# A change to a kernel

A Trainium2 kernel in raw Bass. Each change is traced through the code before it is run; then its result is given, and at the end why.

## The inputs

From the reference program:

~~~python
kernel_name = 'mk_hybrid_d1_jaxref_r4_9bca28'
~~~

The reference program's inputs, by name, type and shape:

~~~text
L0_attn_a_x: float32 [8, 1024, 256]
L0_attn_a_Wq: float32 [256, 256]
L0_attn_a_Wk: float32 [64, 256]
L0_attn_a_Wv: float32 [64, 256]
L0_attn_a_Wo: float32 [256, 256]
L0_attn_a_E: float32 [255, 16]
L0_attn_b_wq: float32 [256, 256]
L0_attn_b_bq: float32 [256]
L0_attn_b_wk: float32 [256, 256]
L0_attn_b_bk: float32 [256]
L0_attn_b_wv: float32 [256, 256]
L0_attn_b_bv: float32 [256]
L0_attn_b_wo: float32 [256, 256]
L0_attn_b_bo: float32 [256]
L0_ffn_w_router: float32 [256, 32]
L0_ffn_w_gate: float32 [32, 256, 256]
L0_ffn_w_up: float32 [32, 256, 256]
L0_ffn_w_down: float32 [32, 256, 256]
~~~

## The kernel

This version passes the check below. Parts that the changes do not touch are left out, as marked.

~~~python
from contextlib import ExitStack
import concourse.bass as bass
from concourse import mybir
F32 = mybir.dt.float32
BF16 = mybir.dt.bfloat16
F32R = mybir.dt.float32r
I32 = mybir.dt.int32
U32 = mybir.dt.uint32
ALU = mybir.AluOpType
ACT = mybir.ActivationFunctionType
AX = mybir.AxisListType
P = 128
B, T, D = 8, 1024, 256
N = B * T
NT = N // P
H, HD = 16, 16
# ... lines 17 to 25 left out
KT = T // P
# ... lines 27 to 30 left out
HALF = T // 2
STEPS = 16
BODY = 4
MOVES = 8
def semaphores(nc, names, **rings):
# ... lines 36 to 39 left out
    for name, n in rings.items():
# ... lines 41 to 50 left out
def wait(eng, sem, count):
    if not isinstance(count, int) or count > 0:
        eng.wait_ge(sem, count)
# ... lines 54 to 101 left out
        last = nc.vector.bn_stats(stats[:, t, :], xc[:, t, :])
# ... lines 103 to 105 left out
        last = nc.vector.bn_aggr(mv[:, t, :], stats[:, t, :])
# ... lines 107 to 117 left out
        last = nc.vector.tensor_scalar(xn[:, t, :], xc[:, t, :], mv[:, t, 0:1], rstd[:, 2, t:t + 1],
                                       ALU.subtract, ALU.mult)
    last.then_inc(s["xn_ready"], 1)
def project(nc, kind, x_dram, X, w, Q, K, V, ident, clear=None, tail=None, turned_w=None, ahead=None):
    A = kind == "A"
# ... lines 123 to 125 left out
    s, give_back = semaphores(nc, "w_in bias_in stat var dev rec shift xn_ready turned xt_ready mm v_mm q1 r1"
                   " v_ready bias_row bias_mm bias_col ones passed combined"
                   " raw_in raw_turned raw_copied e_copied e_diff e_high e_low e_placed preset", x_in=2, parts_out=4, v_out=2)
    with ExitStack() as ctx:
# ... lines 130 to 134 left out
        if A:
# ... lines 136 to 138 left out
            later, rel, qs, ks = ahead
# ... lines 140 to 158 left out
        one = sb("one", [1, 1])
# ... lines 160 to 165 left out
        def bias_loads(sp):
            if A:
                sp.dma_start(brow[0:1, 0, 0:HD], w["E"][0:1, :]).then_inc(s["bias_in"], 16)
                sp.dma_start(brow[0:1, 1, 0:HD], w["E"][NREL - 1:NREL, :]).then_inc(s["bias_in"], 16)
            else:
                sp.dma_start(brow[0:1, 0, :], w["bq"].rearrange("(a n) -> a n", a=1)).then_inc(s["bias_in"], 16)
                sp.dma_start(brow[0:1, 1, :], w["bk"].rearrange("(a n) -> a n", a=1)).then_inc(s["bias_in"], 16)
                sp.dma_start(bv[:, :], w["bv"].rearrange("(a n) -> a n", a=1).broadcast_to([P, nv])).then_inc(s["w_in"], 16)
        def bias_columns(dve):
            nc.vector.memset(one[:, :], 1.0)
            nc.vector.memset(vs[:, :, :, :, :, :], 1.0).then_inc(s["ones"], 1)
            dve.wait_ge(s["bias_in"], 32)
# ... lines 178 to 197 left out
        def chunks(eng, stages, loop=True):
            def body(i):
                for j in (0, 1):
                    for lag, step in stages:
                        k = j + lag
                        if not isinstance(i, int) or 0 <= 2 * i + k < 2 * B:
                            step(2 * i + k, k % 2, i + k // 2)
# ... lines 205 to 213 left out
        with nc.Block() as block:
            @block.sync
            def _(sp):
                def load(c, half, b):
                    wait_apart(sp, s, s["xn_ready"], c - 1)
                    sp.dma_start(xin[:, half, :, :],
                                 x_dram[b, half * HALF:(half + 1) * HALF, :]
                                 .rearrange("(t p) d -> p t d", p=P)).then_inc(s["x_in"][half], 16)
                def store(c, half, b):
# ... lines 223 to 227 left out
                    tok = slice(half * HALF, (half + 1) * HALF)
# ... lines 229 to 244 left out
                if A:
                    sp.wait_ge(s["e_low"], 1)
                    for p in range(2):
                        for at, part in enumerate((0, 1, 0)):
                            row = 64 * p + at * HD
                            sp.dma_start(rel[row:row + HD, :].bitcast(F32),
# ... lines 251 to 260 left out
            def _(dve):
# ... lines 262 to 269 left out
                def combine_chunk(c, half, b):
# ... lines 271 to 273 left out
                    for t in range(CT):
                        row = X[:, c * CT + t, :]
                        last = nc.vector.scalar_tensor_tensor(out=row, in0=yt[:, half, t, :], scalar=gate[:, c * CT + t:c * CT + t + 1],
                                                              in1=row, op0=ALU.mult, op1=ALU.add)
# ... lines 278 to 288 left out
                def split(c, half, b):
# ... lines 290 to 305 left out
                    for m, (prod, rows, col) in enumerate(tensors):
                        dve.wait_ge(s["q1"], M * c + (M if A and m > 1 else m + 1))
                        first, second = parts[0:rows, m, 0, :].bitcast(F32), parts[0:rows, m, 1, :]
                        if col is None:
                            last = nc.vector.tensor_tensor(second, pR[prod][0:rows, :], first, ALU.subtract)
                        else:
                            last = nc.vector.scalar_tensor_tensor(out=second, in0=pR[prod][0:rows, :], scalar=bcol[0:rows, col:col + 1],
# ... lines 313 to 317 left out
            def _(act):
# ... lines 319 to 325 left out
                def first_parts(first, past):
                    def step(c, half, b):
                        for m in range(first, past):
                            prod, rows, col = tensors[m]
                            act.wait_ge(s["mm"], len(products) * c + (prod + 1))
                            wait(act, s["parts_out"][m], (2 * b + half) * (32 if A and m > 1 else 16))
                            if col is None:
                                last = nc.scalar.copy(parts[0:rows, m, 0, :], pR[prod][0:rows, :])
                            else:
                                last = nc.scalar.activation(parts[0:rows, m, 0, :], pR[prod][0:rows, :], ACT.Identity,
                                                            bias=bcol[0:rows, col:col + 1])
                            last.then_inc(s["q1"], 1)
                    return step
                def normalize(c, half, b):
                    act.wait_ge(s["shift"], c + 1)
                    wait(act, s["turned"], c - 1)
                    for t in range(CT):
                        last = nc.scalar.activation(xn[:, half, t, :], X[:, c * CT + t, :], ACT.Identity,
                                                    bias=rstd[:, 0, t:t + 1], scale=rstd[:, 2, t:t + 1])
# ... lines 345 to 364 left out
            def _(pool):
# ... lines 366 to 373 left out
                if A:
                    nc.gpsimd.memset(ks[:, :, :, :].bitcast(F32), 1.0)
                    nc.gpsimd.memset(qs[:, :, :, :].bitcast(F32), 0.0).then_inc(s["preset"], 1)
# ... lines 377 to 380 left out
            def _(pe):
# ... lines 382 to 399 left out
                def products_of(first, past):
                    def step(c, half, b):
                        wait(pe, s["r1"], M * c)
                        for k in range(first, past):
                            wT, at, rows = products[k]
                            for d in range(2):
                                last = nc.tensor.matmul(pR[k][0:rows, :], wT[:, d, at:at + rows],
                                                        xT[:, half, d, :], start=(d == 0), stop=(d == 1))
                            last.then_inc(s["mm"], 1)
                    return step
# ... lines 410 to 415 left out
                            last = nc.tensor.transpose(pw[:, n % 2, half, :], raws[k][:, a, half * P:(half + 1) * P], ident[:, :])
                        last.then_inc(s["raw_turned"], 1)
                    n = len(slabs)
                    pe.wait_ge(s["raw_copied"], n - 1)
                    nc.tensor.transpose(pw[0:HD, n % 2, 0, :], eraw[:, 0, :], ident[:, :])
                    nc.tensor.transpose(pw[0:HD, n % 2, 1, 0:NREL - P], eraw[0:NREL - P, 1, :],
                                        ident[0:NREL - P, 0:NREL - P]).then_inc(s["raw_turned"], 1)
                chunks(pe, [(0, multiply), (0, products_of(0, 2)), (1, turn), (0, products_of(2, len(products)))])
    give_back()
WIN = KT
WINDOWS = UNITS * WIN
K2 = 3 * HD
KZ = 62
K2M = KZ + 2
NREL2 = NREL - 1
HEADS = (0, 2, 1, 3)
LEAD_MAX = 13
LEAD_REL = 20
LEAD_TURN = 5
BANDS = 3
BIASES = 8
SUMS = 2 * 2 * HG * HALF // P
LAST = UNITS // BODY - 1
def windows(stages):
    for k in range(-3 * WIN - 1, WINDOWS + 2 * WIN):
        for ahead, every, step in stages:
            if 0 <= k + ahead < WINDOWS and (k + ahead) % every == 0:
                step(k + ahead)
def ring_places(A):
# ... lines 445 to 453 stand in the diff
    return OV.rearrange("i q j (h r) t -> i r (q j h) t", h=HG)[body, HD].rearrange("n (a t) -> n a t", t=SUMS)
def inverse_of(RD, body):
    return RD[body].rearrange("q h (a t) -> (q h a) t", t=SUMS)
def attend(nc, kind, Q, K, V, OV, RD, qs, ks, rel, RR, MD, identF, residual=None, clear=None):
    A = kind == "A"
    names = "pe_full pe_free max_full max_free nm_ready ms_hi ms_ready md_out probs_used ot_copied sums_in inverted rd_out bias_row"
    rings = dict(qs_in=BODY, m_in=BODY, ks_in=3, v_in=2, od_out=2)
    if A:
        names, rings = names + " far_max tail_ready band_ready", dict(rings, rel_out=4, bias_in=BIASES)
    s, give_back = semaphores(nc, names, **rings)
    NV = 1 if A else HG
    RING, MAXRING, PARTS = (4, 3, 2) if A else (3, 4, 1)
    at_ring = ring_places(A)
    with ExitStack() as ctx:
        def sb(name, shape, dt=F32):
            return ctx.enter_context(nc.sbuf_tensor(f"{kind}a_{name}", shape, dt))
        def psum(name, shape):
            return ctx.enter_context(nc.psum_tensor(f"{kind}a_{name}", shape, F32))
        vals = sb("vals", [P, 2, KT, NV, VW])
        probs = sb("probs", [P, 2, HG, HALF])
        osb = sb("osb", [P, 2, HALF])
        sums, inv = sb("sums", [P, 2, SUMS]), sb("inv", [P, 2, SUMS])
        bo = sb("bo", [P, D]) if residual else None
        nm = sb("nm", [P, 2, HG * 4])
        ms = sb("ms", [P, 2, HG * 4], F32R)
        mT = sb("mT", [2 * HG * 4, P], F32R)
        if A:
            mpart = sb("mpart", [P, 2, HG * 4, 3])
            relsb = sb("relsb", [P, 4, 2, REL])
            bias = sb("bias", [P, BIASES, 2, 3 * P])
            near = sb("near", [P, BANDS, HG, 4, 3 * P])
        pE = psum("pE", [P, RING, HALF])
        pM = psum("pM", [P, MAXRING, HALF])
        pO = psum("pO", [P, HALF])
        def place(g):
            u, w = divmod(g, WIN)
            return u, w, (u // 4, (u // 2) % 2, u % 2)
        def window(block):
# ... lines 492 to 504 stand in the diff
            @block.sync
            def _(sp):
                def load_queries(g):
                    u, _, (body, jj, qh) = place(g)
                    if u >= BODY:
                        sp.wait_ge(s["pe_full"], at_ring["s", WIN * (u - BODY + 1) - 1, 3] + 1)
                    src = Q.rearrange("i s (d a p) t -> i p s d a t", d=HD, p=2)
                    for p in range(2):
                        for at, part in enumerate((0, 0, 1)):
                            row = 64 * p + at * HD
                            sp.dma_start(qs[row:row + HD, u % BODY, :, :].bitcast(F32),
                                         src[body, p, part, :, 2 * jj:2 * jj + 2, qh * HALF:(qh + 1) * HALF]
                                         ).then_inc(s["qs_in"][u % BODY], 16)
                def load_keys(g):
                    u, _, (body, jj, _) = place(g)
                    if u == 0:
                        return
                    if u >= 6:
                        sp.wait_ge(s["pe_full"], at_ring["s", WIN * (u - 4) - 1, 3] + 1)
                    slot = (u // 2) % 3
                    for p in range(2):
                        for at, part in enumerate((0, 1, 0)):
                            row = 64 * p + at * HD
                            sp.dma_start(ks[row:row + HD, slot, :, :].bitcast(F32),
                                         keys_of(body, part, jj, p)).then_inc(s["ks_in"][slot], 16)
                def load_values(g):
                    u, _, (body, jj, _) = place(g)
                    wait(sp, s["probs_used"], WIN * (u - 2))
                    sp.dma_start(vals[:, jj, :, :, :].rearrange("p k h c -> p (k h c)"),
                                 V[body, :, jj, :, :].rearrange("p k c -> p (k c)")).then_inc(s["v_in"][jj], 16)
                def store_relative(g):
                    sp.wait_ge(s["tail_ready"], g + 1)
                    sp.dma_start(RR[(g // WIN) % 2, 2 * (g % WIN):2 * (g % WIN) + 2, :, P + 1:P + 1 + REL]
                                 .rearrange("q p c -> p q c"), relsb[:, g % 4, :, :]).then_inc(s["rel_out"][g % 4], 16)
# ... lines 539 to 546 stand in the diff
                    sp.dma_start(bias[:, g % BIASES, :, :], src).then_inc(s["bias_in"][g % BIASES], 16)
                def store_max(g):
                    u = g // WIN
                    sp.wait_ge(s["pe_free"], at_ring["t", u] + 1)
                    sp.dma_start(MD[u % BODY], mT[:, :].bitcast(F32)).then_inc(s["md_out"], 16)
                def load_max(g):
                    u = g // WIN
                    sp.wait_ge(s["md_out"], 16 * (u + 1))
                    src = MD.rearrange("b (s a p r) q -> b p s a r q", s=2, a=2, p=2)
                    for p in range(2):
                        row = 64 * p + KZ
                        sp.dma_start(qs[row:row + 2, u % BODY, :, :].bitcast(F32).rearrange("s a (r q) -> s a r q", q=P),
                                     src[u % BODY, p]).then_inc(s["m_in"][u % BODY], 16)
                def store_out(g):
                    u, _, (body, jj, qh) = place(g)
                    sp.wait_ge(s["ot_copied"], u + 1)
                    sp.dma_start(OV[body, qh, jj], osb[:, u % 2, :]).then_inc(s["od_out"][u % 2], 16)
                def load_sums(g):
                    body = g // (BODY * WIN)
                    if body == LAST:
                        return
                    for k in range(2):
                        sp.wait_ge(s["od_out"][k], 16 * BODY // 2 * (body + 1))
                    sp.dma_start(sums[:, body % 2, :], sums_of(OV, body)).then_inc(s["sums_in"], 16)
                def store_inverse(g):
                    body = g // (BODY * WIN)
                    if body == LAST:
                        return
                    sp.wait_ge(s["inverted"], body + 1)
                    sp.dma_start(inverse_of(RD, body),
                                 inv[:, body % 2, :]).then_inc(s["rd_out"], 16)
                def clear_rows(g):
                    zeros, zeroed, buf = clear
                    part = g // (UNITS * WIN // (2 * B))
# ... lines 581 to 585 left out
                windows([(24, WIN, load_queries), (20, 2 * WIN, load_keys), (14, 2 * WIN, load_values)]
                        + ([(LEAD_REL - 1, 1, store_relative), (LEAD_REL - 3, 1, load_relative)] if A else [])
                        + [(LEAD_TURN - 1, WIN, store_max), (LEAD_TURN - 2, WIN, load_max), (-WIN - 2, WIN, store_out),
                           (-BODY * WIN - 5, BODY * WIN, load_sums), (-BODY * WIN - 11, BODY * WIN, store_inverse)]
                        + ([(0, UNITS * WIN // (2 * B), clear_rows)] if clear else []))
# ... lines 591 to 596 left out
            def _(pe):
                def scores(n):
                    def step(g):
                        u, w, (_, _, qh) = place(g)
                        h, row = HEADS[n], 64 * (HEADS[n] % 2)
                        if w == 0 and n == 0:
                            pe.wait_ge(s["m_in"][u % BODY], 32 * (u // BODY + 1))
                        wait(pe, s["pe_free"], at_ring["s", g, n] - RING + 1)
                        out = pE[:, at_ring["s", g, n] % RING, :]
                        keys = ks[row:row + K2M, (u // 2) % 3]
                        if not A:
                            nc.tensor.matmul(out, keys[:, h // 2, w * P:(w + 1) * P], qs[row:row + K2M, u % BODY, h // 2, :],
                                             start=True, stop=True).then_inc(s["pe_full"], 1)
                            return
                        left = [b for b in range(4) if 4 * qh + b >= w + 2]
                        right = [b for b in range(4) if 4 * qh + b <= w - 2]
                        for v, blocks in ((0, left), (1, right)):
                            if blocks:
                                cols = slice(blocks[0] * P, (blocks[-1] + 1) * P)
                                last = nc.tensor.matmul(out[:, cols], keys[:, v, w * P:(w + 1) * P],
                                                        qs[row:row + K2M, u % BODY, h // 2, cols], start=True, stop=True)
                        if len(left) + len(right) == 4:
                            last.then_inc(s["pe_full"], 1)
                    return step
                def near_scores(n):
                    def step(g):
                        u, w, (_, _, qh) = place(g)
                        blocks = [b for b in range(4) if abs(w - 4 * qh - b) <= 1]
                        if w == 0 and n == 0:
                            pe.wait_ge(s["band_ready"], 2 * (u + 1))
                        for b in blocks:
                            r = w - 4 * qh - b
                            last = nc.tensor.transpose(pE[:, at_ring["s", g, n] % RING, b * P:(b + 1) * P],
                                                       near[:, u % BANDS, HEADS[n], b, (r + 1) * P:(r + 2) * P], identF[:, :])
                        if blocks:
                            last.then_inc(s["pe_full"], 1)
                    return step
                def maximum(odd, half):
                    def step(g):
                        u, w, (_, _, qh) = place(g)
                        h, qb, row = 2 * (w // 4) + odd, w % 4, 64 * odd
                        bank = 2 * reduced(u, h, qb) // PARTS - 2 + half
                        out = pM[:, bank % MAXRING, :]
                        if w == 0 and odd and half == 0:
                            pe.wait_ge(s["qs_in"][u % BODY], 96 * (u // BODY + 1))
                            if u % 2 == 0:
                                pe.wait_ge(s["ks_in"][(u // 2) % 3], 96 * (u // 6 + 1))
                        if A:
                            wait(pe, s["max_free"], bank - MAXRING + 1)
                        elif half == 0:
                            wait(pe, s["max_free"], (bank - MAXRING) // 2 + 1)
                        query = qs[row:row + KZ, u % BODY, h // 2, qb * P:(qb + 1) * P]
                        keys = ks[row:row + KZ, (u // 2) % 3]
                        if not A:
                            last = nc.tensor.matmul(out, query, keys[:, h // 2, half * HALF:(half + 1) * HALF],
                                                    start=True, stop=True)
                        else:
                            q = 4 * qh + qb
                            runs, col = [], 0
                            for v, first, n in ((1, q + 2, KT - q - 2), (0, 0, min(q + 2, KT))):
                                while n > 0:
                                    m = min(n, 4 - col % 4)
                                    runs.append((col, v, first, m))
                                    col, first, n = col + m, first + m, n - m
                            for c, v, first, m in runs:
                                if c // 4 == half:
                                    last = nc.tensor.matmul(out[:, (c % 4) * P:(c % 4 + m) * P], query,
                                                            keys[:, v, first * P:(first + m) * P], start=True, stop=True)
# ... lines 665 to 681 stand in the diff
                        if w == 0:
                            if u % 2 == 0:
                                pe.wait_ge(s["v_in"][jj], 16 * (u // 4 + 1))
                            wait(pe, s["ot_copied"], u)
                        pe.wait_ge(s["pe_free"], at_ring["s", g, 3] + 1)
                        for h in range(HG):
                            last = nc.tensor.matmul(pO[h * VW:(h + 1) * VW, queries], vals[:, jj, w, 0 if A else h, :],
                                                    probs[:, g % 2, h, queries], start=(w == 0 and queries.start == 0),
                                                    stop=(w == WIN - 1 and last_part),
                                                    tile_position=(0, h * VW))
                        if last_part:
                            last.then_inc(s["probs_used"], 1)
                    return step
                def turn_max(g):
                    u = g // WIN
                    pe.wait_ge(s["ms_ready"], u + 1)
                    wait(pe, s["pe_free"], at_ring["t", u] - RING + 1)
# ... lines 699 to 708 stand in the diff
            @block.vector
            def _(dve):
                def maximum(g):
                    u, w, (_, _, qh) = place(g)
                    if A and w == 0:
                        wait(dve, s["band_ready"], 2 * (u - 1))
                        if u >= BANDS:
                            dve.wait_ge(s["pe_full"], at_ring["s", WIN * (u - BANDS + 1) - 1, 3] + 1)
                    qb = w % 4
                    for odd in (1, 0):
                        h = 2 * (w // 4) + odd
                        at = h * 4 + qb
                        bank = 2 * reduced(u, h, qb) // PARTS - 2
                        first, second = (pM[:, (bank + half) % MAXRING, :] for half in range(2))
                        if not A:
                            both = pM[:, bank % MAXRING:bank % MAXRING + 2, :].rearrange("p a k -> p (a k)")
                            dve.wait_ge(s["max_full"], reduced(u, h, qb))
                            nc.vector.reduce_max(nm[:, u % 2, at:at + 1], both, AX.X, negate=True).then_inc(s["max_free"], 1)
                            continue
                        dve.wait_ge(s["max_full"], reduced(u, h, qb) - 1)
                        nc.vector.reduce_max(mpart[:, u % 2, at, 0:1], first, AX.X).then_inc(s["max_free"], 1)
                        dve.wait_ge(s["max_full"], reduced(u, h, qb))
                        blocks = window(4 * qh + qb)
                        far, lo = (KT - len(blocks)) * P - HALF, (blocks[0] + 1) * P
                        r = relative_of(u, h, qb)
# ... lines 734 to 740 stand in the diff
                        dve.wait_ge(s["max_free"], 2 * PARTS * (g + 1))
                        if A:
                            of = slice(2 * (w - 3), 2 * (w + 1))
                            nc.vector.reduce_max(nm[:, u % 2, of], mpart[:, u % 2, of, :], AX.X,
                                                 negate=True).then_inc(s["nm_ready"], 1)
                    if w == WIN - 1:
                        if A:
                            dve.wait_ge(s["nm_ready"], 2 * (u + 1))
                        if u > 0:
                            dve.wait_ge(s["pe_free"], at_ring["t", u - 1] + 1)
                        nc.vector.tensor_copy(ms[:, 0, :], nm[:, u % 2, :]).then_inc(s["ms_hi"], 1)
                        dve.wait_ge(s["ms_hi"], u + 1)
                        nc.vector.tensor_tensor(ms[:, 1, :], nm[:, u % 2, :], ms[:, 0, :].bitcast(F32),
                                                ALU.subtract).then_inc(s["ms_ready"], 1)
                def invert(g):
                    body = g // (BODY * WIN)
                    if body == LAST:
                        return
                    dve.wait_ge(s["sums_in"], 16 * (body + 1))
                    wait(dve, s["rd_out"], 16 * (body - 1))
                    nc.vector.reciprocal(inv[:, body % 2, :], sums[:, body % 2, :]).then_inc(s["inverted"], 1)
                windows([(LEAD_MAX, 1, maximum), (-BODY * WIN - 9, BODY * WIN, invert)])
            @block.gpsimd
            def _(pool):
                def tail(g):
                    pool.wait_ge(s["pe_free"], at_ring["r", g] + 1)
                    nc.gpsimd.tensor_copy(relsb[:, g % 4, :, NREL2:REL],
                                          relsb[:, g % 4, :, NREL2 - 1:NREL2].broadcast_to([P, 2, P])).then_inc(s["tail_ready"], 1)
                def band(g):
# ... lines 770 to 772 left out
                    edge, lo = (0, P) if qh == 0 else (3, 0)
                    rest = slice(1, 4) if qh == 0 else slice(0, 3)
                    for h in (2 * two, 2 * two + 1):
                        m = nm[:, u % 2, h * 4:(h + 1) * 4]
                        one = near[:, u % BANDS, h, edge, lo:lo + 2 * P]
# ... lines 778 to 780 left out
                    last.then_inc(s["band_ready"], 1)
# ... lines 782 to 787 left out
                if A:
                    windows([(LEAD_REL, 1, tail), (LEAD_MAX - 3, 4, band)])
            @block.scalar
            def _(act):
                def exp(n):
                    def step(g):
                        act.wait_ge(s["pe_full"], at_ring["s", g, n] + 1)
                        if n == 0:
                            wait(act, s["probs_used"], g - 1)
                        nc.scalar.activation(probs[:, g % 2, HEADS[n], :], pE[:, at_ring["s", g, n] % RING, :],
                                             ACT.Exp).then_inc(s["pe_free"], 1)
                    return step
                def copy_relative(g):
                    act.wait_ge(s["pe_full"], at_ring["r", g] + 1)
                    if g >= 4:
                        act.wait_ge(s["rel_out"][g % 4], 16 * (g // 4))
                    nc.scalar.copy(relsb[:, g % 4, :, 0:NREL2], pE[:, at_ring["r", g] % RING, 0:2 * NREL2]
                                   .rearrange("p (q c) -> p q c", q=2)).then_inc(s["pe_free"], 1)
                def copy_max(g):
                    u = g // WIN
                    act.wait_ge(s["pe_full"], at_ring["t", u] + 1)
                    wait(act, s["md_out"], 16 * u)
                    nc.scalar.copy(mT[:, :], pE[0:2 * HG * 4, at_ring["t", u] % RING, 0:P]).then_inc(s["pe_free"], 1)
                def copy_out(g):
                    u = g // WIN
                    act.wait_ge(s["probs_used"], WIN * (u + 1))
                    wait(act, s["od_out"][u % 2], 16 * (u // 2))
                    nc.scalar.copy(osb[:, u % 2, :], pO[:, :]).then_inc(s["ot_copied"], 1)
                for p in range(2):
                    for at, part in enumerate((0, 1, 0)):
# ... lines 818 to 826 stand in the diff
    for k in range(-4, 2 * B + 4):
        for ahead, step in stages:
            if 0 <= k + ahead < 2 * B:
                step(k + ahead)
def after_attention(nc, kind, x_dram, X, OV, RD, w, woT, identF, BUF, gate, gidx, sent, before):
    A = kind == "A"
    BN = 4
    s, give_back = semaphores(
        nc, "w_in divided wo_mm added stats aggr var dev rec shifts xn_ready moved_on turned xt_ready"
        " routed shifted mask iota set choosing ranking oh cum ranked row placed weighed sums_in inverted rd_out",
        o_in=BN, d_in=BN, x_in=2)
    with ExitStack() as ctx:
        def sb(name, shape, dt=F32):
            return ctx.enter_context(nc.sbuf_tensor(f"{kind}o_{name}", shape, dt))
        def psum(name, shape):
            return ctx.enter_context(nc.psum_tensor(f"{kind}o_{name}", shape, F32))
        wr = sb("wr", [P, 2, E])
        sums, inv = sb("sums", [P, SUMS]), sb("inv", [P, SUMS])
        osl, den = sb("osl", [P, BN, 2, CHUNK]), sb("den", [P, BN, 2, CHUNK])
        xin = sb("xin", [P, 2, CT, D]) if A else None
        stats, mv = sb("stats", [P, CT, 6]), sb("mv", [P, 2, CT, 2])
        rstd = sb("rstd", [P, 2, 5, CT])
        xn = sb("xn", [P, BN, CT, D])
        xT = sb("xT", [P, 2, CHUNK])
        LG = sb("LG", [P, NT, E])
        upper = sb("upper", [P, P], BF16)
        allone = sb("allone", [P, P], BF16)
        ei = sb("ei", [P, E])
        eint = sb("eint", [P, E], I32)
# ... lines 856 to 870 left out
        with nc.Block() as block:
            @block.sync
            def _(sp):
# ... lines 874 to 885 left out
                def load_x(c):
                    b, half = divmod(c, 2)
                    wait(sp, s["added"], c - 1)
                    sp.dma_start(xin[:, c % 2, :, :], x_dram[b, half * HALF:(half + 1) * HALF, :]
# ... lines 890 to 977 left out
            def _(pool):
                def place(c):
                    first, rank, row, past, last_row = choice[:, c % 2, 0, :], choice[:, c % 2, 1, :], *(
# ... lines 981 to 984 left out
                    nc.gpsimd.tensor_scalar(row, first, float(CAP), float(E * CAP - 1), ALU.mult, ALU.add).then_inc(s["row"], 1)
                    pool.wait_ge(s["row"], 4 * c + 1)
                    nc.gpsimd.tensor_tensor(row, row, rank, ALU.add)
                    nc.gpsimd.tensor_scalar(past, gate[:, here], -65536.0, 65536.0, ALU.mult, ALU.add).then_inc(s["row"], 1)
                    pool.wait_ge(s["row"], 4 * c + 2)
                    nc.gpsimd.tensor_tensor(row, row, past, ALU.add).then_inc(s["row"], 1)
                    pool.wait_ge(s["row"], 4 * c + 3)
                    nc.gpsimd.tensor_scalar(last_row, row, float(E * CAP - 1), None, ALU.min).then_inc(s["row"], 1)
                    pool.wait_ge(s["row"], 4 * c + 4)
                    nc.gpsimd.tensor_copy(gidx[:, here], last_row)
                    nc.gpsimd.tensor_copy(sidx[:, here], row).then_inc(s["placed"], 1)
# ... lines 996 to 1012 left out
            def _(act):
# ... lines 1014 to 1016 left out
                def normalize(c):
                    r = rstd[:, c % 2]
                    act.wait_ge(s["shifts"], c + 1)
                    for t in range(CT):
                        if c >= BN:
                            act.wait_ge(sent[c % BN * CT + t], before + 16 * (c // BN))
                        last = nc.scalar.activation(xn[:, c % BN, t, :], X[:, c * CT + t, :], ACT.Identity,
                                                    bias=r[:, 3, t:t + 1], scale=r[:, 2, t:t + 1])
# ... lines 1025 to 1029 left out
                def add_normalized(c):
                    r = rstd[:, c % 2]
                    for t in range(CT):
                        last = nc.scalar.activation(X[:, c * CT + t, :], X[:, c * CT + t, :], ACT.Identity,
                                                    bias=r[:, 3, t:t + 1], scale=r[:, 4, t:t + 1])
# ... lines 1035 to 1080 left out
def experts(nc, name, w, BUF, YD, identF):
# ... lines 1082 to 1087 left out
    with ExitStack() as ctx:
# ... lines 1089 to 1100 left out
        def expert_loop(eng, stages):
            def body(i):
                for j in range(R):
                    for lag, step in stages:
                        k = j + lag
                        if not isinstance(i, int) or 0 <= R * i + k < E:
                            step(R * i + k, k % R, i + k // R)
# ... lines 1108 to 1226 left out
def block_kernel(nc, x, a_wq, a_wk, a_wv, a_wo, emb, b_wq, b_bq, b_wk, b_bk, b_wv, b_bv, b_wo, b_bo,
# ... lines 1228 to 1233 left out
    OV = nc.dram_tensor("attended", (2 * B, 2, 2, P, HALF), F32).ap()
    RD = nc.dram_tensor("reciprocals", (2 * B, 2, 2 * HG, HALF), F32).ap()
    RR = nc.dram_tensor("relative_rows", (2, STEPS, P, RELROW), F32).ap()
    MD = nc.dram_tensor("maxima", (BODY, 2 * HG * 4, P), F32).ap()
    BUF = nc.dram_tensor("expert_in", (E * CAP, D), F32).ap()
    YD = nc.dram_tensor("expert_out", (E * CAP, D), F32).ap()
    with ExitStack() as ctx:
# ... lines 1241 to 1246 left out
        qs, ks = sb("attend_q", [P, BODY, 2, HALF], F32R), sb("attend_k", [P, 3, 2, T], F32R)
# ... lines 1248 to 1269 left out
        project(nc, "A", x, None, wa, Q, KA, VA, identF, clear=(zeros, clearing["zeroed"], RR),
                ahead=([(a_wo, woTA, as_is, 1.0), (b_wq, wqTB, by_width, 0.25), (b_wk, wkTB, by_width, 1.0),
                        (b_wv, wvTB, as_is, 1.0), (b_wo, woTB, as_is, 1.0)], rel, qs, ks))
        attend(nc, "A", Q, KA, VA, OV, RD, qs, ks, rel, RR, MD, identF,
# ... lines 1274 to 1276 left out
        X = sb("X", [P, NT, D])
        moved = [ctx.enter_context(nc.semaphore(f"moved{k}")) for k in range(MOVES)]
        sent = [ctx.enter_context(nc.semaphore(f"sent{k}")) for k in range(2 * MOVES)]
        for kind, w, before in (("A", wa, 0), ("B", wb, 16 * (NT // (2 * MOVES)))):
            if kind == "B":
                project(nc, "B", None, X, wb, Q, KB, VB, identF,
                        tail=(YD, gate, gidx, moved, 0), turned_w=(wqTB, wkTB, wvTB))
                attend(nc, "B", Q, KB, VB, OV, RD, qs, ks, None, None, MD, identF, residual=(X, wb["bo"]))
# ... lines 1285 to 1308 left out
~~~

## The check

Each version is built for the chip and then run in the instruction-level simulator with its race detector on. The run must end, and the outputs must be finite and agree with the reference within bounds. A version can fail by a data race, a semaphore race, a deadlock, NaN or inf, wrong values, a read of memory that it has not written, or a refusal by the build. The simulator fills memory that was never written with NaN and refuses most reads of bytes that still belong to an earlier tile. The race detector takes semaphore waits and drains, with what follows from them, as order. Queue order serves between TensorE's matmuls and transposes, except in the row-tile case below; on another engine it does not order a compute instruction's write after an earlier compute instruction's read, whatever the distance. It also counts as data races, when nothing orders them, two engines on one PSUM bank and 32-partition quadrant, reads included; two matmuls from different row tiles of one tiling mode into one bank and quadrant; and two Pool instructions in which different Q7 cores both read or both write the same 16 partitions, the cores being counted from each operand's start partition. A wait on an engine's compute instruction covers its earlier compute instructions. Most reads of SBUF or PSUM bytes last written under another tensor's name are refused, padding included.

## Change 1, to the kernel above

~~~diff
--- before.py
+++ after.py
@@ -445,9 +445,9 @@
     found = {}
     def put(*what):
         found[what] = len(found)
-    windows(([(LEAD_REL, 1, lambda g: put("r", g))] if A else [])
-            + [(0, 1, lambda g: put("s", g, 0)), (0, 1, lambda g: put("s", g, 1)),
-               (0, 1, lambda g: put("s", g, 2)), (0, 1, lambda g: put("s", g, 3)),
+    windows([(0, 1, lambda g: put("s", g, 0)), (0, 1, lambda g: put("s", g, 1))]
+            + ([(LEAD_REL, 1, lambda g: put("r", g))] if A else [])
+            + [(0, 1, lambda g: put("s", g, 2)), (0, 1, lambda g: put("s", g, 3)),
                (LEAD_TURN, WIN, lambda g: put("t", g // WIN))])
     return found
 def sums_of(OV, body):
@@ -492,13 +492,13 @@
             return [r for r in (-1, 0, 1) if 0 <= block + r < KT]
         def of_relative(g):
             u, j = divmod(g, WIN)
-            return u, 2 * (j // 4) + 1 - j % 2, 2 * ((j % 4) // 2)
+            return u, 2 * (j // 4), j % 4
         def keys_of(body, part, jj, p):
             if A:
                 return K.rearrange("v i s (d g) t -> i s g d v t", d=HD)[body, part, jj]
             return K.rearrange("i s (d a p) t -> i s p d a t", d=HD, p=2)[body, part, p, :, 2 * jj:2 * jj + 2, :]
         def relative_of(u, h, qb):
-            return WIN * u + 4 * (h // 2) + 2 * (qb // 2) + 1 - h % 2
+            return WIN * u + 4 * (h // 2) + qb
         def reduced(u, h, qb):
             return PARTS * (2 * (WIN * u + 4 * (h // 2) + qb) + 2 - h % 2)
         with nc.Block() as block:
@@ -539,8 +539,7 @@
                 def load_relative(g):
                     sp.wait_ge(s["rel_out"][g % 4], 16 * (g // 4 + 1))
                     if g >= BIASES:
-                        u, h, qb = of_relative(g - BIASES)
-                        sp.wait_ge(s["max_free"], reduced(u, h, qb + 1))
+                        sp.wait_ge(s["max_free"], reduced(*of_relative(g - BIASES)))
                     base = RR[(g // WIN) % 2, 2 * (g % WIN):2 * (g % WIN) + 2, :, :]
                     src = bass.AP(tensor=base.tensor, offset=base.offset + P - 1,
                                   ap=[[RELROW - 1, P], [P * RELROW, 2], [1, 3 * P]])
@@ -665,17 +664,20 @@
                         if A or half == 1:
                             last.then_inc(s["max_full"], 1)
                     return step
-                def relative(g):
-                    u, h, qb = of_relative(g)
-                    row = 64 * (h % 2)
-                    if g % WIN == 0:
-                        pe.wait_ge(s["qs_in"][u % BODY], 96 * (u // BODY + 1))
-                    wait(pe, s["pe_free"], at_ring["r", g] - RING + 1)
-                    for k in range(2):
+                def relative(k):
+                    def step(g):
+                        u, h, qb = of_relative(g)
+                        row = 64 * k
+                        if k == 0:
+                            if g % WIN == 0:
+                                pe.wait_ge(s["qs_in"][u % BODY], 96 * (u // BODY + 1))
+                            wait(pe, s["pe_free"], at_ring["r", g] - RING + 1)
                         last = nc.tensor.matmul(pE[:, at_ring["r", g] % RING, k * NREL2:(k + 1) * NREL2],
-                                                qs[row:row + K2, u % BODY, h // 2, (qb + k) * P:(qb + k + 1) * P],
+                                                qs[row:row + K2, u % BODY, h // 2, qb * P:(qb + 1) * P],
                                                 rel[row:row + K2, :], start=True, stop=True)
-                    last.then_inc(s["pe_full"], 1)
+                        if k == 1:
+                            last.then_inc(s["pe_full"], 1)
+                    return step
                 def weigh(queries, last_part):
                     def step(g):
                         u, w, (_, jj, _) = place(g)
@@ -699,10 +701,10 @@
                     nc.tensor.matmul(pE[0:2 * HG * 4, at_ring["t", u] % RING, 0:P],
                                      ms[:, :, :].rearrange("p s r -> p (s r)").bitcast(F32),
                                      identF[:, :], start=True, stop=True).then_inc(s["pe_full"], 1)
-                windows(([(LEAD_REL, 1, relative)] if A else [])
-                        + [(0, 1, scores(0)), (LEAD_MAX, 1, maximum(1, 0)), (0, 1, scores(1)), (LEAD_MAX, 1, maximum(1, 1))]
-                        + ([(0, 1, near_scores(0)), (0, 1, near_scores(1))] if A else [])
+                windows([(0, 1, scores(0)), (LEAD_MAX, 1, maximum(1, 0)), (0, 1, scores(1)), (LEAD_MAX, 1, maximum(1, 1))]
+                        + ([(LEAD_REL, 1, relative(0)), (0, 1, near_scores(0)), (0, 1, near_scores(1))] if A else [])
                         + [(-1, 1, weigh(slice(0, HALF) if A else slice(0, HALF // 2), A))]
+                        + ([(LEAD_REL, 1, relative(1))] if A else [])
                         + [(0, 1, scores(2)), (LEAD_MAX, 1, maximum(0, 0)), (0, 1, scores(3)), (LEAD_MAX, 1, maximum(0, 1))]
                         + ([(0, 1, near_scores(2)), (0, 1, near_scores(3))] if A else [(-1, 1, weigh(slice(HALF // 2, HALF), True))])
                         + [(LEAD_TURN, WIN, turn_max)])
@@ -734,7 +736,7 @@
                         nc.vector.reduce_max(mpart[:, u % 2, at, 1:2], second[:, 0:far], AX.X)
                         dve.wait_ge(s["bias_in"][r % BIASES], 16 * (r // BIASES + 1))
                         nc.vector.tensor_tensor_reduce(out=near[:, u % BANDS, h, qb, lo:lo + len(blocks) * P],
-                                                       in0=second[:, far:HALF], in1=bias[:, r % BIASES, qb % 2, lo:lo + len(blocks) * P],
+                                                       in0=second[:, far:HALF], in1=bias[:, r % BIASES, h % 2, lo:lo + len(blocks) * P],
                                                        scale=1.0, scalar=-3.0e38, op0=ALU.add, op1=ALU.max,
                                                        accum_out=mpart[:, u % 2, at, 2:3]).then_inc(s["max_free"], 1)
                     if w % 4 == 3:
@@ -818,9 +820,8 @@
                         row = 64 * p + at * HD
                         act.dma_start(ks[row:row + HD, 0, :, :].bitcast(F32),
                                       keys_of(0, part, 0, p)).then_inc(s["ks_in"][0], 16)
-                windows(([(LEAD_REL, 1, copy_relative)] if A else [])
-                        + [(0, 1, exp(0)), (0, 1, exp(1))]
-                        + ([(-WIN, WIN, copy_out), (0, 1, exp(2))] if A else [(0, 1, exp(2)), (-WIN, WIN, copy_out)])
+                windows([(0, 1, exp(0)), (0, 1, exp(1))]
+                        + ([(LEAD_REL, 1, copy_relative), (-WIN, WIN, copy_out), (0, 1, exp(2))] if A else [(0, 1, exp(2)), (-WIN, WIN, copy_out)])
                         + [(0, 1, exp(3)), (LEAD_TURN, WIN, copy_max)])
     give_back()
 def in_steps(*stages):
~~~

### Trace

1. The hunks in order.
 - `ring_places`: "r" moves from first in a window to after `("s", g, 1)`. This renumbers the `pE` slots and the counts of `pe_full`/`pe_free`.
 - `of_relative`/`relative_of`: a relative result now holds two heads of one query block instead of two blocks of one head.
 - `load_relative`: the `max_free` wait on a `bias` slot.
 - `relative` becomes `relative(0)` and `relative(1)`: rows of `qs` and `rel`, and columns of one `pE` bank.
 - PE stage list: the halves go before `near_scores(0)` and after `weigh`.
 - DVE: the `bias` index becomes `h % 2`.
 - ACT: `copy_relative` moves after `exp(1)`.

2. Mapping. Does DVE read the result that PE made? For g = 13, u = 1 and j = 5, so `of_relative` gives h = 2, qb = 1. Half k reads `qs[64*k:64*k+48, 1, 1, 128:256]`. Plane h//2 = 1 on row half k is head 2+k. DVE for head 3, qb 1 takes r = 8 + 4 + 1 = 13 and `bias[:, 5, 1, ...]`. Head 2 takes the same r with index 0. The last, g = 8u+7, gives h = 2, qb = 3, and r = 8u+4+3 agrees. The mapping is consistent.

3. Reuse of `bias`. Is slot g % 8 overwritten before both heads have read it? `load_relative(8)` waits for `reduced(0, 0, 0)` = 2*(0+2) = 4. DVE adds 2 for odd head 1 and 2 for even head 0, so 4 covers both reads. For g = 21, the predecessor 13 gives `reduced(1, 2, 1)` = 2*(2*13+2) = 56. Fourteen windows (0 to 13) of 4 increments are 56, which agrees. The reader of 13 stands at step k = 0 and the load of 21 at step k = 21-17 = 4, so the wait is also reachable.

4. Ring order. With "r" active, a steady window is s0, s1, r, s2, s3. For PE, a window without near blocks gives `pe_full` at `scores(0)`, `scores(1)`, `relative(1)`, `scores(2)`, `scores(3)`. A window with near blocks gives it at `near_scores(0)`, `near_scores(1)`, `relative(1)`, then `near_scores(2)`, `near_scores(3)`. Only the second half increments for r, so both forms match the ring. ACT runs exp(0), exp(1), `copy_relative`, exp(2), exp(3), again matching, with `copy_max` last.

5. Can this order hang? `relative(0)` waits for `pe_free` ≥ r-3, which reaches back to the preceding window's s2. `weigh` waits for the preceding window's s3. `copy_relative` waits for `relative(1)`, and PE needs no result of it before then. `copy_out` at k = 8 waits for `probs_used` ≥ 8, supplied by `weigh(7)` at k = 8, ahead of `relative(1)` in the PE queue. `scores(2)` waits four places back. No cycle appears.

6. Operand lifetime. `relative(0)` at g % 8 = 0 waits for `qs_in` = 96*(u//4+1), all six loads of both row halves. `relative(1)` follows it in the PE queue, so its rows 64 to 111 are loaded too. `load_queries` for u ≥ 4 waits for the final score of unit u-4, long after that unit's relative products. The operands close here.

7. Now the two writes themselves:
 `row = 64 * k`
 `last = nc.tensor.matmul(pE[:, at_ring["r", g] % RING, k * NREL2:(k + 1) * NREL2], qs[row:row + K2, ...`
 K2 = 48. Half 0 contracts SBUF partitions 0 to 47 and half 1 partitions 64 to 111. `pE` is [P, 4, 512] in fp32, 2 KiB per slot, so a slot is a bank. Both halves write all 128 partitions, thus all four quadrants, of one bank at disjoint columns. Before the change, `row = 64 * (h % 2)` was one value for both matmuls of a result. Now they lie in different row tiles of one tiling mode.

8. Do disjoint columns or PE's queue order save this pair? The Trainium skill's PSUM page says two TensorE writes from different row tiles of one mode into one bank and quadrant collide, raising an error or silently giving wrong sums, and that software must synchronise them. The check likewise excludes row tiles from the queue order. A semaphore wait between them would be needed.

9. First trip: `windows` reaches k = -20, where k+20 = 0. `scores` needs k ≥ 0, `maximum` needs k+13 ≥ 0, `near_scores` needs k ≥ 0 and `weigh` needs k-1 ≥ 0. None runs. The PE stream is therefore: wait `qs_in` ≥ 96; half 0 into slot `at_ring["r", 0]` % 4 = 0, columns 0 to NREL2-1; half 1 into slot 0, the next columns. The `pe_free` wait is at 0-4+1 = -3 and vanishes. In any case it precedes half 0. Half 0 has no `then_inc`, and `k == 1` issues no wait.

10. k = -19: half 0 of g = 1 and half 1 of g = 1 are adjacent again, in slot 1. At k = -13 `maximum(1, *)` stands before `relative(0)` and `maximum(0, *)` after `relative(1)`, so still nothing separates the pair. This holds up to k = -1, twenty pairs.

11. Middle trip k = 9: `near_scores(0)`, `near_scores(1)` and `weigh(8)` stand between the halves. `weigh(8)` waits for `pe_free` of ("s", 8, 3), a result produced before half 0 of g = 29, so it says nothing about half 0. The `ot_copied` wait at w == 0 likewise covers `copy_out` of the earlier unit. Whether the intervening full-row products would order the pair need not be settled, as the early trips have none. The last relative trip, at k = WINDOWS-21, has `weigh` between the halves as well.

12. Accumulation bits: each half is a single start/stop matmul. The second start clears bits only and leaves the first half's data, so no value is lost through them.

13. Forecast: mapping, ring counts, bias reuse and queue order close. The pair of row tiles in one `pE` bank is unordered from the first relative result in attention A, whatever the schedule. The race detector should report it as a PSUM data race.

Verdict before the run: it fails with a data race (chance of passing: 4 in 100).

### Result

The version failed with a data race.

~~~text
PsumBankConflict: PSUM bank conflict (core 0): PE WRITE(Aa_pE) and the earlier PE WRITE(Aa_pE) both use PSUM bank 0, partitions 0-31, and nothing orders them: the earlier instruction is PE instruction #385 and engine PE is only synchronized with PE instructions through #384. PSUM collision: two Tensor Engine matmuls from different row tiles (stationary operands at SBUF partitions 0 and 64, tiling mode 64x128) write the same PSUM bank quadrant (partitions 0-127 and 0-127) without ordering. The PE array runs different row tiles of one tiling mode concurrently; on trn2 this is NRT error 1004 (PSUM_COLLISION) at 4 or more fp32 columns per matmul and silently wrong sums at 1-2 columns.
Prior Instruction I-4956 :  PE Matmult wait:S[qs_in0]>=96 out=[dt.float32@Aa_pE_set:[[2048, 128], [1, 254]]] in=[dt.float32r@relative_parts_set:[[254, 48], [1, 254]], dt.float32r@attend_q_set:[[4096, 48], [1, 128]]] start_tensor_calc=True stop_tensor_calc=True tile_size=(64, 128) tile_position=(0, 0) 
Current Instruction I-4957 :  PE Matmult out=[dt.float32@Aa_pE_set+254:[[2048, 128], [1, 254]]] in=[dt.float32r@relative_parts_set+16256:[[254, 48], [1, 254]], dt.float32r@attend_q_set+262144:[[4096, 48], [1, 128]]] start_tensor_calc=True stop_tensor_calc=True tile_size=(64, 128) tile_position=(64, 0)  update:S[pe_full]++1
~~~

## Trying a fix

Step 7 found this, and steps 8 to 10 its missing order: I-4956 has `tile_position=(0, 0)`, I-4957 has `(64, 0)`, and both write `Aa_pE` bank 0. PE is synchronized only through #384, while half 0 is #385. A repair can make half 1 wait for half 0's completion.

~~~diff
--- before.py
+++ after.py
@@ -460,5 +460,5 @@
     rings = dict(qs_in=BODY, m_in=BODY, ks_in=3, v_in=2, od_out=2)
     if A:
-        names, rings = names + " far_max tail_ready band_ready", dict(rings, rel_out=4, bias_in=BIASES)
+        names, rings = names + " far_max tail_ready band_ready half_done", dict(rings, rel_out=4, bias_in=BIASES)
     s, give_back = semaphores(nc, names, **rings)
     NV = 1 if A else HG
@@ -673,9 +673,10 @@
                                 pe.wait_ge(s["qs_in"][u % BODY], 96 * (u // BODY + 1))
                             wait(pe, s["pe_free"], at_ring["r", g] - RING + 1)
+                        else:
+                            pe.wait_ge(s["half_done"], g + 1)
                         last = nc.tensor.matmul(pE[:, at_ring["r", g] % RING, k * NREL2:(k + 1) * NREL2],
                                                 qs[row:row + K2, u % BODY, h // 2, qb * P:(qb + 1) * P],
                                                 rel[row:row + K2, :], start=True, stop=True)
-                        if k == 1:
-                            last.then_inc(s["pe_full"], 1)
+                        last.then_inc(s["pe_full"] if k == 1 else s["half_done"], 1)
                     return step
                 def weigh(queries, last_part):
~~~

Half 0 of result g raises `half_done` to g + 1, and half 1 waits for exactly that before it writes the bank. Half 0 stands earlier in the PE queue, so the wait cannot hang, and the next increment comes after it. `pe_full` keeps one count per result, so the ring numbers stand. The new risks are one more semaphore, taken through the partly hidden `semaphores`, and a later fault in the bias or ring reuse that this message hid. Both look small. Chance of passing: 88 in 100.

The patched version passed the check.

The run confirms that `half_done` orders the two halves of every relative result, and that the mapping, ring counts and bias reuse pass with it in the simulator; the patched version was not run on a chip. The patch cures the fault. It gives up any overlap of half 1 with half 0. Separate banks would be another mend, but `pE`, `pM` and `pO` already take 4 + 3 + 1 = 8 banks in attention A.

## Why change 1 failed

The deciding rule is on the Trainium skill's PSUM page: matmuls from different row tiles of one tiling mode may not write one bank and quadrant at the same time, and software has to order them. Before the change, `row = 64 * (h % 2)` gave both matmuls of a result the same row tile, so queue order was enough. A chip would be harmed too: the page gives an error at 4 or more fp32 columns, and each half writes 254.

The trace in hindsight. Steps 7 to 10 decided it. Step 11 is false in "`near_scores(0)`, `near_scores(1)` and `weigh(8)` stand between the halves": at g = 9, u = 1, w = 1 and qh = 1, so `abs(w - 4 * qh - b)` is at least 3, `blocks` is empty and only `weigh(8)` issues. Step 5 is false where a "t" result intervenes: "reaches back to the preceding window's s2"; there the order is s2, s3, t, s0, s1, r, so r-4 is s3. Neither touches the finding. The pass of the patched version supports the mapping, ring counts and bias reuse of steps 2 to 6 in the simulator. Whether the products between later halves would order them, left open in step 11, was not run.

To carry over. When a change puts matmuls that write one PSUM bank and quadrant in different row tiles of one tiling mode, check that the later one is ordered after the completion of the earlier one, for instance by a semaphore wait; disjoint columns do not make the pair safe, and the TensorE queue does not order different row tiles.
